# A change to a kernel

A Trainium2 kernel in raw Bass. Each change is traced through the code before it is run; then its result is given, and at the end why.

## The inputs

The reference program's inputs, by name, type and shape:

~~~text
x: float32 [4, 512, 256]
ctx_1024: float32 [4, 64, 256]
L0_attn_q_weight: float32 [256, 16, 16]
L0_attn_v_weight: float32 [256, 16, 16]
L0_attn_out_w: float32 [256, 256]
L0_attn_out_b: float32 [256]
L0_xattn_Wq: float32 [256, 1024]
L0_xattn_bq: float32 [1024]
L0_xattn_Wk: float32 [256, 1024]
L0_xattn_bk: float32 [1024]
L0_xattn_Wv: float32 [256, 1024]
L0_xattn_bv: float32 [1024]
L0_xattn_Wo: float32 [1024, 256]
L0_xattn_bo: float32 [256]
L0_ffn_Ws: float32 [256, 8]
L0_ffn_bs: float32 [8]
L0_ffn_W1: float32 [8, 256, 1024]
L0_ffn_b1: float32 [8, 1024]
L0_ffn_W2: float32 [8, 1024, 256]
L0_ffn_b2: float32 [8, 256]
~~~

## The kernel

This version passes the check below. Parts that the changes do not touch are left out, as marked.

~~~python
def build_program(nc, A, out):
    import concourse.bass as bass
    from concourse import mybir
    from concourse.alu_op_type import AluOpType as ALU
    from contextlib import ExitStack
    import numpy as np
    F32, F32R, BF16 = mybir.dt.float32, mybir.dt.float32r, mybir.dt.bfloat16
    I32, U32 = mybir.dt.int32, mybir.dt.uint32
    ACT = mybir.ActivationFunctionType
    AX = mybir.AxisListType
    P = 128
    T, B, D = A["x"].shape
    ROWS = T * B
    NT = ROWS // P
    NJ = B // P
    MC = D // P
    HS = A["L0_attn_q_weight"].shape[1]
    HD = D // HS
    CB, CK, _ = A["ctx_1024"].shape
    HX = 16
    DK = A["L0_xattn_Wq"].shape[1] // HX
    HK = HX * CK
    NC = HX * DK // P
    E = A["L0_ffn_Ws"].shape[1]
    CAP = ROWS // E
    F = A["L0_ffn_W1"].shape[2]
    FC = F // P
    NH = CAP // P
    PAIRS = [(0, 1), (1, 2), (2, 3), (0, 2), (1, 3), (0, 3)]
    NP = len(PAIRS)
    NBITS = 30
    SEARCHES = NBITS // 2
    EPS = 1e-5
    NV = 5
# ... lines 35 to 37 left out
    xn3_dram = nc.dram_tensor("xn3_rows", (ROWS, D), F32, kind="Internal").ap()
# ... lines 39 to 78 left out
    ctx = ExitStack()
    with ctx:
        sem = lambda name: ctx.enter_context(nc.semaphore(name))
        def region(tensors, stack=None):
            got = [(stack or ctx).enter_context(nc.sbuf_tensor(n, s, d)) for n, s, d in tensors]
            return got if len(got) > 1 else got[0]
        def overlay(*sets):
# ... lines 86 to 89 left out
            for k in order[:-1]:
                with ExitStack() as turn:
                    got[k] = [turn.enter_context(nc.sbuf_tensor(n, s, d)) for n, s, d in sets[k]]
            got[order[-1]] = [ctx.enter_context(nc.sbuf_tensor(n, s, d)) for n, s, d in sets[order[-1]]]
            return [got[k] for k in range(len(sets))]
        ident, mask16 = region([("ident", [P, P], F32), ("mask16", [P, P], F32)])
# ... lines 96 to 99 left out
        bias_cols, b1_cols = region([("bias_cols", [P, 3 * NC], F32), ("b1_cols", [P, E * FC], F32)])
# ... lines 101 to 112 left out
        (X,), (onehot, iota_rep, xg) = overlay(
            [("X", [P, NT, D], F32)],
            [("onehot", [P, 2, P, NT], BF16), ("iota_rep", [P, P, NT], BF16), ("xg", [P, 2, NH, D], F32)])
# ... lines 116 to 122 left out
        (H_hi, H_lo), attn, (W2_hi, W2_lo), (_, W2_raw) = overlay(
            [("H_hi", [P, CB, NC, D], F32R), ("H_lo", [P, CB, NC, D], F32R)],
            [("xn1", [P, T, D], F32), ("xnT", [P, MC, T, P], F32), ("q", [P, 2, T, D], F32),
             ("dif0", [P, NP, D], F32), ("sq", [P, NP, D], F32), ("acc", [P, T, D], F32),
             ("wqa", [P, MC, D], F32), ("wva", [P, MC, D], F32),
             ("owa", [P, MC, D], F32), ("owT", [P, MC, D], F32), ("Nw", [P, MC, D], F32),
             ("MTs", [P, MC, P], F32), ("dist", [P, NP, HS], F32), ("ex", [P, NP, HS], F32),
             ("den", [P, T, HS], F32), ("rden", [P, T, HS], F32),
             ("Wk", [P, MC, HK], F32), ("ctx_sb", [P, 2, D], F32), ("bias_raw", [3 * NC, P], F32),
             ("b1_raw", [E * FC, P], F32),
             ("outb_bc", [P, D], F32), ("Wq", [P, MC, HK], F32)],
            [("W2_hi", [P, 4, FC, D], F32R), ("W2_lo", [P, 4, FC, D], F32R)],
            [("beside2", [P, 4, FC, D], F32), ("W2_raw", [P, 4, FC, D], F32)])
        (xn1, xnT, q, dif0, sq, acc, wqa, wva, owa, owT, Nw, MTs, dist, ex, den, rden, Wk, ctx_sb,
         bias_raw, b1_raw, outb_bc, Wq) = attn
        dif = [dif0[:], Wq[:].rearrange("p a n -> p (a n)")[:, 0:NP * D].rearrange("p (a n) -> p a n", a=NP)]
        (WqT, mixT, _, ctxT, Wv, Wo), late, ffn = overlay(
# ... lines 140 to 153 left out
        prob, xn2, xT_hi, xT_lo, xn3, PT_hi, PT_lo = late
        (xgT_hi, xgT_lo, hbuf, ybuf, keys, thr, trial, base, reached, flags, step_i, cnt, gt, eq,
         rank_gt, rank_eq, ones_f, offs, vals, vals_h, posm, second, list_sb, rest, b2_bc, logits, rowmax) = ffn
        banks = [ctx.enter_context(nc.psum_tensor(f"bank{i}", [P, 512], F32)) for i in range(8)]
        ld_x = [sem(f"ld_x{j}") for j in range(NJ)]
        ld = {n: sem(f"ld_{n}") for n in ("cols", "ctx", "wqa", "attw", "outb", "small", "wq", "wk", "wv")}
        xn3_stored = sem("xn3_stored")
        x2_stored = sem("x2_stored")
        ident_ready, consts_ready, ones_ready = sem("ident_ready"), sem("consts_ready"), sem("ones_ready")
        pool_order, dve_order = sem("pool_order"), sem("dve_order")
        full = [sem(f"full{b}") for b in range(8)]
        cols_ready, ctxT_ready, owT_ready, MT_ready, Nw_ready = (
            sem(n) for n in ("cols_ready", "ctxT_ready", "owT_ready", "MT_ready", "Nw_ready"))
        WqT_ready, bq_placed, kv_ready = (
            sem(n) for n in ("WqT_ready", "bq_placed", "kv_ready"))
        G_hi_ready, G_ready = (sem(n) for n in ("G_hi_ready", "G_ready"))
        V_zeroed, V_ready = (sem(n) for n in ("V_zeroed", "V_ready"))
        H_hi_ready, H_ready = sem("H_hi_ready"), sem("H_ready")
        var1_ready, rstd1_ready, xn1_ready, xnT_ready, q_ready = (
            sem(n) for n in ("var1_ready", "rstd1_ready", "xn1_ready", "xnT_ready", "q_ready"))
        dif_ready, sq_ready, dist_ready, ex_ready, weighted, summed, scaled, mixed, mixT_ready = (
            sem(n) for n in ("dif_ready", "sq_ready", "dist_ready", "ex_ready", "weighted", "summed", "scaled",
                             "mixed", "mixT_ready"))
        xb_ready, x1_ready, var2_ready, rstd2_ready = (
            sem(n) for n in ("xb_ready", "x1_ready", "var2_ready", "rstd2_ready"))
        turns = [("cols", 7, cols_ready, 2), ("ctxT", 4, ctxT_ready, 1)]
        turns += [(f"T0{m}", m, xnT_ready, m + 1) for m in range(MC)]
        turns += [(f"q0{m}", 2 + m, q_ready, m + 1) for m in range(2)]
        turns += [("owT", 5, owT_ready, 1), ("MT", 6, MT_ready, 1), ("WqT0", 7, WqT_ready, 1), ("N", 5, Nw_ready, 1),
                  ("WqT1", 6, WqT_ready, 2), ("WqT2", 7, WqT_ready, 3), ("WqT3", 5, WqT_ready, 4)]
        def chunk_turns(c):
            K_next = [(f"KT{c + 1}", 4, kv_ready, 2 * c + 4)] if c + 1 < NC else []
            return (K_next + [(f"G{c}{m}", 5 + (MC * c + m) % 3, G_ready, MC * c + m + 1) for m in range(MC)]
                    + [(f"VT{c}", 4, V_ready, 2 * c + 2)])
        CHUNKS_AT = {0: (0,), 1: (1,), 2: (2,), 3: (3, 4), 4: (5, 6, 7)}
        def block_turns(what, j):
            bank, by = {"T": (0, xnT_ready), "M": (0, mixT_ready), "q": (2, q_ready), "y": (2, x1_ready)}[what]
            return [(f"{what}{j}{m}", bank + m, by, 2 * j + m + 1) for m in range(2)]
        turns += [("KT0", 4, kv_ready, 2)]
        for s in range(NJ + 1):
            if s + 1 < NJ:
                turns += block_turns("T", s + 1) + block_turns("q", s + 1)
            turns += chunk_turns(CHUNKS_AT[s][0])
            if s >= 1:
                turns += block_turns("M", s - 1) + block_turns("y", s - 1)
            for c in CHUNKS_AT[s][1:]:
                turns += chunk_turns(c)
        part1 = len(turns)
        for c in range(NC):
            turns += [(f"H{c}{m}", (5, 7)[m], H_ready, 2 * c + m + 1) for m in range(2)]
# ... lines 204 to 206 left out
        for what, b, by, count in turns:
# ... lines 208 to 212 left out
        def bank_free(what):
            b, _, before = where[what]
            if before:
                nc.tensor.wait_ge(*before)
            return banks[b]
        def bank_full(eng, what):
            b, n, _ = where[what]
            eng.wait_ge(full[b], n + 1)
            return banks[b]
        def filled(mm, what):
            mm.then_inc(full[where[what][0]], 1)
        block = ctx.enter_context(nc.Block())
        v3 = lambda ap, a: ap.rearrange("p (a n) -> p a n", a=a)
# ... lines 226 to 230 left out
        def sp_part1(sp):
            def load_x(j):
                sp.dma_start(X[:, j::NJ, :], x_rows[:, j::NJ, :]).then_inc(ld_x[j], 16)
            load_x(0)
            sp.dma_start(wqa[:], wq_s).then_inc(ld["wqa"], 16)
            load_x(1)
            sp.dma_start(ctx_sb[:], ctx_rows).then_inc(ld["ctx"], 16)
            sp.dma_start(owa[:], ow_s).then_inc(ld["attw"], 16)
            sp.dma_start(wva[:], wv_s).then_inc(ld["attw"], 16)
            sp.dma_start(Wq[:], chunked(A["L0_xattn_Wq"])).then_inc(ld["wq"], 16)
            sp.dma_start(Wk[:], chunked(A["L0_xattn_Wk"])).then_inc(ld["wk"], 16)
            load_x(2)
            load_x(3)
            sp.dma_start(Wv[:], chunked(A["L0_xattn_Wv"])).then_inc(ld["wv"], 16)
            sp.dma_start(Wo[:], chunked(A["L0_xattn_Wo"])).then_inc(xn3_stored, 16)
        def pool_constants(pool, order):
# ... lines 247 to 253 left out
        def pool_tables(pool, order):
            g = nc.gpsimd
            order(g.memset(mask16[:], 1.0 / HD ** 0.5))
            m16 = mask16[:].rearrange("p (a n) -> p a n", n=HD)
            order(g.affine_select(out=m16, in_=m16, compare_op=ALU.is_ge, fill=0.0, base=0,
                                  pattern=[[-HD, P // HD], [0, HD]], channel_multiplier=1))
            order(g.affine_select(out=m16, in_=m16, compare_op=ALU.is_ge, fill=0.0, base=HD - 1,
                                  pattern=[[HD, P // HD], [0, HD]], channel_multiplier=-1))
            order(g.memset(blk_ones[:], 1.0))
            b16 = blk_ones[:].rearrange("p (a n) -> p a n", n=NT)
            order(g.affine_select(out=b16, in_=b16, compare_op=ALU.is_ge, fill=0.0, base=0,
# ... lines 265 to 280 left out
        def pool_part1(pool, order):
            g = nc.gpsimd
            def inverse_std(tiles, var_ready, n, done):
                pool.wait_ge(var_ready, n)
                order(g.tensor_scalar(rstd[:, tiles], mv[:, tiles, 1], EPS, None, ALU.add))
                k = len(range(*tiles.indices(NT)))
                order(g.tensor_tensor(rstd[:, tiles], rstd[:, tiles], neg_half[:, 0:k], ALU.pow))
                order(g.tensor_tensor(nmean[:, tiles], mv[:, tiles, 0], rstd[:, tiles], ALU.mult))
                g.tensor_scalar(nmean[:, tiles], nmean[:, tiles], -1.0, None, ALU.mult).then_inc(done, 1)
            inverse_std(slice(0, NT, NJ), var1_ready, 1, rstd1_ready)
            pool_tables(pool, order)
            inverse_std(slice(1, NT, NJ), var1_ready, 2, rstd1_ready)
            pool.wait_ge(ld["outb"], 16)
            for s in range(NJ):
                if s >= 1:
                    pool.wait_ge(scaled, s)
                    g.tensor_tensor(acc[:], acc[:], q[:, (s - 1) % 2], ALU.add).then_inc(mixed, 1)
                if s + 2 < NJ:
                    inverse_std(slice(s + 2, NT, NJ), var1_ready, s + 3, rstd1_ready)
                pool.wait_ge(xn1_ready, T * (s + 1))
                g.tensor_tensor(X[:, s::NJ, :], X[:, s::NJ, :],
                                outb_bc[:].unsqueeze(1).to_broadcast([P, T, D]), ALU.add).then_inc(xb_ready, 1)
# ... lines 303 to 309 left out
            inverse_std(slice(NJ - 2, NT, NJ), var2_ready, NJ - 1, rstd2_ready)
            inverse_std(slice(NJ - 1, NT, NJ), var2_ready, NJ, rstd2_ready)
        def pair_sums(eng, w, order):
            order(eng.tensor_tensor(acc[:, 0:2, :], w[:, 0:2, :], w[:, 3:5, :], ALU.add))
            order(eng.tensor_tensor(acc[:, 2:4, :], w[:, 1:3, :], w[:, 3:5, :], ALU.add))
            order(eng.tensor_tensor(acc[:, 1:3, :], acc[:, 1:3, :], w[:, 0:3:2, :], ALU.subtract))
            return eng.tensor_tensor(acc[:, 0:4:3, :], acc[:, 0:4:3, :], w[:, 5:6, :].to_broadcast([P, 2, D]), ALU.add)
        def act_part1(act):
            a = nc.scalar
            def normalise(j):
# ... lines 320 to 326 left out
            def xnT_evac(j):
                for m in range(MC):
                    ps = bank_full(act, f"T{j}{m}")
                    a.activation(xnT[:, m], v3(ps[:], T), ACT.Copy).then_inc(xnT_ready, 1)
            def q_evac(j, *halves):
                if j >= 2:
                    act.wait_ge(mixed, j - 1)
                for m in halves or range(2):
                    ps = bank_full(act, f"q{j}{m}")
                    a.activation(q[:, j % 2, 2 * m:2 * m + 2], v3(ps[:], 2), ACT.Copy).then_inc(q_ready, 1)
            def squares(j):
                act.wait_ge(dif_ready, j + 1)
                if j >= 1:
                    act.wait_ge(dist_ready, j)
                a.activation(sq[:], dif[j % 2], ACT.Square).then_inc(sq_ready, 1)
            def weights_of(j):
                act.wait_ge(dist_ready, j + 1)
                if j >= 1:
                    act.wait_ge(weighted, j)
                a.activation(ex[:], dist[:], ACT.Exp, scale=-1.0 / HD ** 0.5).then_inc(ex_ready, 1)
            def K_evac(c):
                ps = bank_full(act, f"KT{c}")
                if c == 0:
# ... lines 350 to 357 left out
            def K_ahead(c):
                if c + 1 < NC:
                    K_evac(c + 1)
            def V_evac(c):
                ps = bank_full(act, f"VT{c}")
                for h in range(2):
                    s = slice(h * DK, (h + 1) * DK)
                    a.activation(V_bd[s, c, :, h, :], v3(ps[s, 0:CB * CK], CB), ACT.Identity,
                                 bias=bias_cols[s, 2 * NC + c:2 * NC + c + 1]).then_inc(V_ready, 1)
            def G_evac(c):
                for m in range(MC):
                    ps = bank_full(act, f"G{c}{m}")
                    a.activation(G_hi[:, :, m, c * P:(c + 1) * P], v3(ps[:], CB), ACT.Copy,
                                 scale=DK ** -0.5).then_inc(G_hi_ready, 1)
                V_evac(c)
            act.wait_ge(ident_ready, 1)
            a.activation(warm[:], ident[:, 0:1], ACT.Exp)
            for k, name in enumerate(("L0_xattn_bq", "L0_xattn_bk", "L0_xattn_bv")):
# ... lines 376 to 380 left out
            act.dma_start(bs_bc[:], row_broadcast(A["L0_ffn_bs"], E)).then_inc(ld["small"], 16)
            act.dma_start(ws_sb[:], chunked(A["L0_ffn_Ws"])).then_inc(ld["small"], 16)
            act.wait_ge(ld_x[0], 16)
            xnT_evac(0)
            ps = bank_full(act, "ctxT")
            a.activation(ctxT[:], v3(ps[:], MC), ACT.Copy).then_inc(ctxT_ready, 1)
            normalise(1)
            q_evac(0)
            ps = bank_full(act, "owT")
            a.activation(owT[:], v3(ps[:], MC), ACT.Copy).then_inc(owT_ready, 1)
            xnT_evac(1)
            ps = bank_full(act, "cols")
            a.activation(bias_cols[:], ps[:, 0:3 * NC], ACT.Copy).then_inc(cols_ready, 1)
            a.activation(b1_cols[:], ps[:, 32:32 + E * FC], ACT.Copy).then_inc(cols_ready, 1)
            ps = bank_full(act, "N")
            a.activation(Nw[:], v3(ps[:], MC), ACT.Copy).then_inc(Nw_ready, 1)
            squares(0)
            weights_of(0)
            K_evac(0)
            for s in range(NJ + 1):
                if 1 <= s and s + 1 < NJ:
                    xnT_evac(s + 1)
                if 1 <= s < NJ:
                    squares(s)
                if s + 1 < NJ:
                    q_evac(s + 1, 0)
                if 1 <= s < NJ:
                    weights_of(s)
                if s + 1 < NJ:
                    q_evac(s + 1, 1)
                K_ahead(CHUNKS_AT[s][0])
                G_evac(CHUNKS_AT[s][0])
                if s >= 1:
                    for m in range(MC):
                        ps = bank_full(act, f"M{s - 1}{m}")
                        a.activation(mixT[:, m], v3(ps[:], T), ACT.Copy).then_inc(mixT_ready, 1)
                if s + 2 < NJ:
                    normalise(s + 2)
                for c in CHUNKS_AT[s][1:]:
                    K_ahead(c)
                    G_evac(c)
        def dve_part1(dve, order):
            v = nc.vector
            def statistics(j, var_ready):
                for t in range(T):
                    ins = v.bn_stats(stats[:, t * NJ + j, :], X[:, t * NJ + j, :])
                order(ins)
                for t in range(T):
                    ins = v.bn_aggr(mv[:, t * NJ + j, :], stats[:, t * NJ + j, :])
                ins.then_inc(var_ready, 1)
            def low_parts(c):
                for m in range(MC):
                    ps = bank_full(dve, f"G{c}{m}")
                    dve.wait_ge(G_hi_ready, MC * c + m + 1)
                    s = slice(c * P, (c + 1) * P)
                    v.scalar_tensor_tensor(out=G_lo[:, :, m, s], in0=v3(ps[:], CB), scalar=DK ** -0.5,
                                           in1=raw(G_hi[:, :, m, s]), op0=ALU.mult, op1=ALU.subtract).then_inc(G_ready, 1)
            def WqT_evac(k):
                ps = v3(bank_full(dve, f"WqT{k}")[:], 2)
                for c in range(2):
                    ins = v.tensor_scalar(WqT[:, 2 * k + c, 0:D - 1], ps[:, c, 0:D - 1], ps[:, c, D - 1:D], None,
                                          ALU.subtract)
                ins.then_inc(WqT_ready, 1)
            def add_residual(j):
                dve.wait_ge(xb_ready, j + 1)
                for m in range(2):
                    ps = bank_full(dve, f"y{j}{m}")
                    rows = X[:, 2 * m * NJ + j:(2 * m + 1) * NJ + j + 1:NJ, :]
                    v.tensor_tensor(rows, v3(ps[:], 2), rows, ALU.add).then_inc(x1_ready, 1)
            def statistics2(j):
                dve.wait_ge(x1_ready, 2 * (j + 1))
                statistics(j, var2_ready)
            def scale(j):
                dve.wait_ge(summed, j + 1)
                v.tensor_tensor(by_head(acc[:]), by_head(acc[:]),
                                rden[:].rearrange("p a h -> p (a h)").unsqueeze(2).to_broadcast([P, T * HS, HD]),
                                ALU.mult).then_inc(scaled, 1)
            by_head = lambda ap: ap.rearrange("p a (h d) -> p (a h) d", d=HD)
            for j in range(2):
                dve.wait_ge(ld_x[j], 16)
                statistics(j, var1_ready)
            dve.wait_ge(consts_ready, 1)
            v.tensor_copy(trials_i[:], trials_f[:]).then_inc(ones_ready, 1)
            ps = bank_full(dve, "MT")
            v.tensor_tensor(MTs[:], v3(ps[:, 0:MC * P], MC), mask16[:].unsqueeze(1).to_broadcast([P, MC, P]),
                            ALU.mult).then_inc(MT_ready, 1)
            for s in range(NJ + 1):
                if s < NJ:
                    Q, w = q[:, s % 2], dif[s % 2]
                    dve.wait_ge(q_ready, 2 * (s + 1))
                    if s == 1:
                        dve.wait_ge(WqT_ready, NC // 2)
                    v.tensor_tensor(w[:, 0:3], Q[:, 1:4], Q[:, 0:3], ALU.subtract)
                    v.tensor_tensor(w[:, 3:5], Q[:, 2:4], Q[:, 0:2], ALU.subtract)
                    v.tensor_tensor(w[:, 5:6], Q[:, 3:4], Q[:, 0:1], ALU.subtract).then_inc(dif_ready, 1)
                if s == 0:
                    dve.wait_ge(cols_ready, 1)
                    v.tensor_copy(WqT[:, :, D - 1], bias_cols[:, 0:NC]).then_inc(bq_placed, 1)
                    for k in range(NC // 2):
                        WqT_evac(k)
                if 2 <= s < NJ:
                    add_residual(s - 2)
                if 1 <= s < NJ:
                    scale(s - 1)
                if 2 <= s < NJ:
                    statistics2(s - 2)
                if s < NJ:
                    if s + 2 < NJ:
                        dve.wait_ge(ld_x[s + 2], 16)
                        statistics(s + 2, var1_ready)
                    dve.wait_ge(sq_ready, s + 1)
                    if s >= 1:
                        dve.wait_ge(ex_ready, s)
                    v.tensor_reduce(dist[:].rearrange("p a h -> p (a h)"),
                                    sq[:].rearrange("p a (h d) -> p (a h) d", d=HD), AX.X, ALU.add).then_inc(dist_ready, 1)
                    dve.wait_ge(ex_ready, s + 1)
                    v.tensor_tensor(den[:, 0:2], ex[:, 0:2], ex[:, 3:5], ALU.add)
                    order(v.tensor_tensor(den[:, 2:4], ex[:, 1:3], ex[:, 3:5], ALU.add))
                    order(v.tensor_tensor(den[:, 1:3], den[:, 1:3], ex[:, 0:3:2], ALU.add))
                    order(v.tensor_tensor(den[:, 0:4:3], den[:, 0:4:3], ex[:, 5:6].to_broadcast([P, 2, HS]), ALU.add))
                    order(v.tensor_scalar(den[:], den[:], 1.0, None, ALU.add))
                    order(v.reciprocal(rden[:], den[:]))
                    order(v.tensor_scalar(rden[:, 2:4], rden[:, 2:4], -1.0, None, ALU.mult))
                    v.tensor_tensor(by_head(w), by_head(w),
                                    ex[:].rearrange("p a h -> p (a h)").unsqueeze(2).to_broadcast([P, NP * HS, HD]),
                                    ALU.mult).then_inc(weighted, 1)
                low_parts(CHUNKS_AT[s][0])
                if s == NJ - 1:
                    dve.wait_ge(weighted, NJ)
                    dve.wait_ge(full[1], where[f"M{NJ - 2}1"][1] + 1)
                    pair_sums(v, dif[s % 2], order).then_inc(summed, 1)
                    scale(s)
                    dve.wait_ge(scaled, NJ)
                    v.tensor_tensor(acc[:], acc[:], q[:, s % 2], ALU.add).then_inc(mixed, 1)
                if s >= NJ - 1:
                    add_residual(s - 1)
                    statistics2(s - 1)
                for c in CHUNKS_AT[s][1:]:
                    low_parts(c)
        def pe_part1(pe):
            t = nc.tensor
            def xn_transpose(j):
                pe.wait_ge(xn1_ready, T * (j + 1))
                for m in range(MC):
                    ps = bank_free(f"T{j}{m}")
                    for r in range(T):
                        mm = t.transpose(ps[:, r * P:(r + 1) * P], xn1[:, r, m * P:(m + 1) * P], ident[:])
                    filled(mm, f"T{j}{m}")
# ... lines 529 to 553 left out
            def WqT_transpose(k):
                ps = bank_free(f"WqT{k}")
                for c in (2 * k, 2 * k + 1):
                    for m in range(MC):
                        o = (c % 2) * D + m * P
                        mm = t.transpose(ps[:, o:o + P], Wq[:, m, c * P:(c + 1) * P], ident[:])
                filled(mm, f"WqT{k}")
# ... lines 561 to 565 left out
            def K_ahead(c):
                if c + 1 < NC:
                    K_product(c + 1)
            def V_product(c):
                if c == 0:
                    pe.wait_ge(ld["wv"], 16)
                ps = bank_free(f"VT{c}")
                for m in range(MC):
                    mm = t.matmul(ps[:, 0:CB * CK], Wv[:, m, c * P:(c + 1) * P], ctxT[:, m], start=m == 0, stop=m == MC - 1)
                filled(mm, f"VT{c}")
            def G_product(c):
                pe.wait_ge(kv_ready, 2 * (c + 1))
                kT = kv_bd[:, c % 2].rearrange("p b h k -> p (b h k)")
                for m in range(MC):
                    ps = bank_free(f"G{c}{m}")
                    filled(t.matmul(ps[:], WqT[:, c, m * P:(m + 1) * P], kT, start=True, stop=True), f"G{c}{m}")
                V_product(c)
            pe.wait_ge(ident_ready, 1)
            xn_transpose(0)
            pe.wait_ge(ld["ctx"], 16)
            ps = bank_free("ctxT")
            for m in range(MC):
                for k in range(2):
                    o = m * CB * CK + k * P
                    mm = t.transpose(ps[:, o:o + P], ctx_sb[:, k, m * P:(m + 1) * P], ident[:])
            filled(mm, "ctxT")
            pe.wait_ge(ld["wqa"], 16)
            q_product(0)
            pe.wait_ge(ld["attw"], 32)
            ps = bank_free("owT")
            for m in range(MC):
                for k in range(MC):
                    mm = t.transpose(ps[:, m * D + k * P:m * D + (k + 1) * P], owa[:, k, m * P:(m + 1) * P], ident[:])
            filled(mm, "owT")
            ps = bank_free("MT")
            for m in range(MC):
                for k in range(MC):
                    s = slice(m * P, (m + 1) * P)
                    mm = t.matmul(ps[:, s], wva[:, k, s], wqa[:, k, s], start=k == 0, stop=k == MC - 1)
            filled(mm, "MT")
            xn_transpose(1)
            pe.wait_ge(ld["cols"], 64)
            ps = bank_free("cols")
            t.transpose(ps[:, 0:3 * NC], bias_raw[:], ident[0:3 * NC, 0:3 * NC])
            filled(t.transpose(ps[:, 32:32 + E * FC], b1_raw[:], ident[0:E * FC, 0:E * FC]), "cols")
            pe.wait_ge(ld["wq"], 16)
            WqT_transpose(0)
            pe.wait_ge(MT_ready, 1)
            pe.wait_ge(owT_ready, 1)
            ps = bank_free("N")
            for m in range(MC):
                mm = t.matmul(ps[:, m * D:(m + 1) * D], MTs[:, m], owT[:, m], start=True, stop=True)
            filled(mm, "N")
            for k in range(1, NC // 2):
                WqT_transpose(k)
            pe.wait_ge(ld["wk"], 16)
            pe.wait_ge(ctxT_ready, 1)
            K_product(0)
            pe.wait_ge(WqT_ready, NC // 2)
            pe.wait_ge(bq_placed, 1)
            pe.wait_ge(Nw_ready, 1)
            for s in range(NJ + 1):
                if 1 <= s and s + 1 < NJ:
                    xn_transpose(s + 1)
                if s + 1 < NJ:
                    q_product(s + 1)
                K_ahead(CHUNKS_AT[s][0])
                G_product(CHUNKS_AT[s][0])
                if s >= 1:
                    mix_transpose(s - 1)
                    y_product(s - 1)
                for c in CHUNKS_AT[s][1:]:
                    K_ahead(c)
                    G_product(c)
        LEAD_T, LEAD, LAG = 3, 2, 1
        steps = lambda a, b: [At(0, k, NJ) for k in range(a, b)]
        DONE = LAG + 1
        STEPS = steps(-LEAD_T, NT + DONE)
        H_STEPS = STEPS[:LEAD_T + 1]
        H_BEFORE, H_BEFORE_ACT, H_BEFORE_EXP = ((0, 1), (2, 3), (4, 5), (6, 7)), ((0, 1), (2, 3), (5,), (7,)), {-2: 4, -1: 6}
        def run_steps(step, H_chunk=None, H_before=H_BEFORE):
# ... lines 647 to 815 left out
        PLACES = 4
# ... lines 817 to 825 left out
        def half(nth):
            e, j = nth // 4, nth % 4
            W = slice(j, j + 1) if j < 2 else slice((j - 2) * FC // 2, (j - 1) * FC // 2)
# ... lines 829 to 1063 left out
        EXPERTS = [At(0, e, 2) for e in range(-2, E)]
# ... lines 1065 to 1181 left out
        def dve_part4(dve, order):
# ... lines 1183 to 1192 left out
            LOW_AT = [[(2, 3)], [(1, 4)], [(2, 4)], [(1, 5)], [(2, 5), (1, 6)], [(2, 6), (1, 7)], [(2, 7)], []]
# ... lines 1194 to 1273 left out
def kernel(**inputs):
# ... lines 1275 to 1280 left out
    for name, a in inputs.items():
        a = np.ascontiguousarray(a)
        arrays[f"in_{name}"] = a
        A[name] = nc.dram_tensor(f"in_{name}", a.shape, mybir.dt.from_np(a.dtype), kind="ExternalInput").ap()
    out = nc.dram_tensor("out_x", inputs["x"].shape, mybir.dt.float32, kind="ExternalOutput").ap()
# ... lines 1286 to 1288 left out
~~~

## The check

Each version is built for the chip and then run in the instruction-level simulator with its race detector on. The run must end, and the outputs must be finite and agree with the reference within bounds. A version can fail by a data race, a semaphore race, a deadlock, NaN or inf, wrong values, a read of memory that it has not written, or a refusal by the build. The simulator fills memory that was never written with NaN and refuses most reads of bytes that still belong to an earlier tile.

## Change 1, to the kernel above

~~~diff
--- before.py
+++ after.py
@@ -26,7 +26,7 @@
     F = A["L0_ffn_W1"].shape[2]
     FC = F // P
     NH = CAP // P
-    PAIRS = [(0, 1), (1, 2), (2, 3), (0, 2), (1, 3), (0, 3)]
+    PAIRS = [(0, 1), (0, 2), (0, 3), (2, 3), (1, 3), (1, 2)]
     NP = len(PAIRS)
     NBITS = 30
     SEARCHES = NBITS // 2
@@ -126,14 +126,13 @@
              ("dif0", [P, NP, D], F32), ("sq", [P, NP, D], F32), ("acc", [P, T, D], F32),
              ("wqa", [P, MC, D], F32), ("wva", [P, MC, D], F32),
              ("owa", [P, MC, D], F32), ("owT", [P, MC, D], F32), ("Nw", [P, MC, D], F32),
-             ("MTs", [P, MC, P], F32), ("dist", [P, NP, HS], F32), ("ex", [P, NP, HS], F32),
-             ("den", [P, T, HS], F32), ("rden", [P, T, HS], F32),
+             ("MTs", [P, MC, P], F32), ("dist", [P, NP, HS], F32),
              ("Wk", [P, MC, HK], F32), ("ctx_sb", [P, 2, D], F32), ("bias_raw", [3 * NC, P], F32),
              ("b1_raw", [E * FC, P], F32),
              ("outb_bc", [P, D], F32), ("Wq", [P, MC, HK], F32)],
             [("W2_hi", [P, 4, FC, D], F32R), ("W2_lo", [P, 4, FC, D], F32R)],
             [("beside2", [P, 4, FC, D], F32), ("W2_raw", [P, 4, FC, D], F32)])
-        (xn1, xnT, q, dif0, sq, acc, wqa, wva, owa, owT, Nw, MTs, dist, ex, den, rden, Wk, ctx_sb,
+        (xn1, xnT, q, dif0, sq, acc, wqa, wva, owa, owT, Nw, MTs, dist, Wk, ctx_sb,
          bias_raw, b1_raw, outb_bc, Wq) = attn
         dif = [dif0[:], Wq[:].rearrange("p a n -> p (a n)")[:, 0:NP * D].rearrange("p (a n) -> p a n", a=NP)]
         (WqT, mixT, _, ctxT, Wv, Wo), late, ffn = overlay(
@@ -154,12 +153,20 @@
         prob, xn2, xT_hi, xT_lo, xn3, PT_hi, PT_lo = late
         (xgT_hi, xgT_lo, hbuf, ybuf, keys, thr, trial, base, reached, flags, step_i, cnt, gt, eq,
          rank_gt, rank_eq, ones_f, offs, vals, vals_h, posm, second, list_sb, rest, b2_bc, logits, rowmax) = ffn
-        banks = [ctx.enter_context(nc.psum_tensor(f"bank{i}", [P, 512], F32)) for i in range(8)]
+        bank = lambda i: ctx.enter_context(nc.psum_tensor(f"bank{i}", [P, 512], F32))
+        banks = [bank(0), bank(1)]
+        q_banks = ctx.enter_context(nc.psum_tensor("q_banks", [P, T, D], F32))
+        banks += [q_banks[:, 2 * m:2 * m + 2].rearrange("p a n -> p (a n)") for m in range(2)]
+        banks += [bank(i) for i in range(4, 8)]
+        ex = banks[7][:, 0:(NP + 1) * HS].rearrange("p (a h) -> p a h", h=HS)
+        den = banks[7][:, 128:128 + T * HS].rearrange("p (a h) -> p a h", h=HS)
+        rden = banks[7][:, 256:256 + T * HS].rearrange("p (a h) -> p a h", h=HS)
         ld_x = [sem(f"ld_x{j}") for j in range(NJ)]
         ld = {n: sem(f"ld_{n}") for n in ("cols", "ctx", "wqa", "attw", "outb", "small", "wq", "wk", "wv")}
         xn3_stored = sem("xn3_stored")
         x2_stored = sem("x2_stored")
-        ident_ready, consts_ready, ones_ready = sem("ident_ready"), sem("consts_ready"), sem("ones_ready")
+        ident_ready, mask_ready, consts_ready, ones_ready = (
+            sem(n) for n in ("ident_ready", "mask_ready", "consts_ready", "ones_ready"))
         pool_order, dve_order = sem("pool_order"), sem("dve_order")
         full = [sem(f"full{b}") for b in range(8)]
         cols_ready, ctxT_ready, owT_ready, MT_ready, Nw_ready = (
@@ -176,28 +183,39 @@
                              "mixed", "mixT_ready"))
         xb_ready, x1_ready, var2_ready, rstd2_ready = (
             sem(n) for n in ("xb_ready", "x1_ready", "var2_ready", "rstd2_ready"))
-        turns = [("cols", 7, cols_ready, 2), ("ctxT", 4, ctxT_ready, 1)]
+        turns = [("ctxT", 4, ctxT_ready, 1), ("owT", 5, owT_ready, 1), ("MT", 6, MT_ready, 1)]
         turns += [(f"T0{m}", m, xnT_ready, m + 1) for m in range(MC)]
-        turns += [(f"q0{m}", 2 + m, q_ready, m + 1) for m in range(2)]
-        turns += [("owT", 5, owT_ready, 1), ("MT", 6, MT_ready, 1), ("WqT0", 7, WqT_ready, 1), ("N", 5, Nw_ready, 1),
-                  ("WqT1", 6, WqT_ready, 2), ("WqT2", 7, WqT_ready, 3), ("WqT3", 5, WqT_ready, 4)]
-        def chunk_turns(c):
-            K_next = [(f"KT{c + 1}", 4, kv_ready, 2 * c + 4)] if c + 1 < NC else []
-            return (K_next + [(f"G{c}{m}", 5 + (MC * c + m) % 3, G_ready, MC * c + m + 1) for m in range(MC)]
-                    + [(f"VT{c}", 4, V_ready, 2 * c + 2)])
+        turns += [(f"q0{m}", 2 + m, dif_ready, 1) for m in range(2)]
+        turns += [("cols", 7, cols_ready, 2), ("WqT0", 5, WqT_ready, 1), ("WqT1", 6, WqT_ready, 2),
+                  ("N", 4, Nw_ready, 1)]
         CHUNKS_AT = {0: (0,), 1: (1,), 2: (2,), 3: (3, 4), 4: (5, 6, 7)}
+        LOW_PARTS_AT = {0: (), 1: (0, 1), 2: (2,), 3: (3, 4), 4: (5, 6, 7)}
+        def K_turns(c):
+            return [(f"KT{c}", 4, kv_ready, 2 * c + 2)] if c < NC else []
+        def G_turns(c):
+            return [(f"G{c}{m}", 5 + m, G_ready, MC * c + m + 1) for m in range(MC)]
+        def V_turns(c):
+            return [(f"VT{c}", 4, V_ready, 2 * c + 2)]
         def block_turns(what, j):
-            bank, by = {"T": (0, xnT_ready), "M": (0, mixT_ready), "q": (2, q_ready), "y": (2, x1_ready)}[what]
-            return [(f"{what}{j}{m}", bank + m, by, 2 * j + m + 1) for m in range(2)]
-        turns += [("KT0", 4, kv_ready, 2)]
+            bank, by = {"T": (0, xnT_ready), "M": (0, mixT_ready), "q": (2, dif_ready), "y": (0, x1_ready)}[what]
+            return [(f"{what}{j}{m}", bank + m, by, j + 1 if what == "q" else 2 * j + m + 1) for m in range(2)]
+        turns += block_turns("T", 1) + [("WqT2", 5, WqT_ready, 3), ("WqT3", 6, WqT_ready, 4)]
+        turns += block_turns("q", 1) + K_turns(0)
         for s in range(NJ + 1):
-            if s + 1 < NJ:
-                turns += block_turns("T", s + 1) + block_turns("q", s + 1)
-            turns += chunk_turns(CHUNKS_AT[s][0])
+            first, more = CHUNKS_AT[s][0], CHUNKS_AT[s][1:]
+            turns += K_turns(first + 1)
+            if 1 <= s and s + 1 < NJ:
+                turns += block_turns("T", s + 1)
+            turns += G_turns(first)
+            if 1 <= s and s + 1 < NJ:
+                turns += block_turns("q", s + 1)
             if s >= 1:
-                turns += block_turns("M", s - 1) + block_turns("y", s - 1)
-            for c in CHUNKS_AT[s][1:]:
-                turns += chunk_turns(c)
+                turns += block_turns("M", s - 1)
+            turns += V_turns(first)
+            if s >= 1:
+                turns += block_turns("y", s - 1)
+            for c in more:
+                turns += K_turns(c + 1) + G_turns(c) + V_turns(c)
         part1 = len(turns)
         for c in range(NC):
             turns += [(f"H{c}{m}", (5, 7)[m], H_ready, 2 * c + m + 1) for m in range(2)]
@@ -233,14 +251,14 @@
                 sp.dma_start(X[:, j::NJ, :], x_rows[:, j::NJ, :]).then_inc(ld_x[j], 16)
             load_x(0)
             sp.dma_start(wqa[:], wq_s).then_inc(ld["wqa"], 16)
-            load_x(1)
             sp.dma_start(ctx_sb[:], ctx_rows).then_inc(ld["ctx"], 16)
             sp.dma_start(owa[:], ow_s).then_inc(ld["attw"], 16)
             sp.dma_start(wva[:], wv_s).then_inc(ld["attw"], 16)
+            load_x(1)
+            load_x(2)
             sp.dma_start(Wq[:], chunked(A["L0_xattn_Wq"])).then_inc(ld["wq"], 16)
+            load_x(3)
             sp.dma_start(Wk[:], chunked(A["L0_xattn_Wk"])).then_inc(ld["wk"], 16)
-            load_x(2)
-            load_x(3)
             sp.dma_start(Wv[:], chunked(A["L0_xattn_Wv"])).then_inc(ld["wv"], 16)
             sp.dma_start(Wo[:], chunked(A["L0_xattn_Wo"])).then_inc(xn3_stored, 16)
         def pool_constants(pool, order):
@@ -257,8 +275,10 @@
             m16 = mask16[:].rearrange("p (a n) -> p a n", n=HD)
             order(g.affine_select(out=m16, in_=m16, compare_op=ALU.is_ge, fill=0.0, base=0,
                                   pattern=[[-HD, P // HD], [0, HD]], channel_multiplier=1))
-            order(g.affine_select(out=m16, in_=m16, compare_op=ALU.is_ge, fill=0.0, base=HD - 1,
-                                  pattern=[[HD, P // HD], [0, HD]], channel_multiplier=-1))
+            g.affine_select(out=m16, in_=m16, compare_op=ALU.is_ge, fill=0.0, base=HD - 1,
+                            pattern=[[HD, P // HD], [0, HD]], channel_multiplier=-1).then_inc(mask_ready, 1)
+        def pool_more_tables(pool, order):
+            g = nc.gpsimd
             order(g.memset(blk_ones[:], 1.0))
             b16 = blk_ones[:].rearrange("p (a n) -> p a n", n=NT)
             order(g.affine_select(out=b16, in_=b16, compare_op=ALU.is_ge, fill=0.0, base=0,
@@ -290,13 +310,14 @@
             inverse_std(slice(0, NT, NJ), var1_ready, 1, rstd1_ready)
             pool_tables(pool, order)
             inverse_std(slice(1, NT, NJ), var1_ready, 2, rstd1_ready)
+            pool_more_tables(pool, order)
+            for j in range(2, NJ):
+                inverse_std(slice(j, NT, NJ), var1_ready, j + 1, rstd1_ready)
             pool.wait_ge(ld["outb"], 16)
             for s in range(NJ):
                 if s >= 1:
                     pool.wait_ge(scaled, s)
                     g.tensor_tensor(acc[:], acc[:], q[:, (s - 1) % 2], ALU.add).then_inc(mixed, 1)
-                if s + 2 < NJ:
-                    inverse_std(slice(s + 2, NT, NJ), var1_ready, s + 3, rstd1_ready)
                 pool.wait_ge(xn1_ready, T * (s + 1))
                 g.tensor_tensor(X[:, s::NJ, :], X[:, s::NJ, :],
                                 outb_bc[:].unsqueeze(1).to_broadcast([P, T, D]), ALU.add).then_inc(xb_ready, 1)
@@ -310,10 +331,10 @@
             inverse_std(slice(NJ - 2, NT, NJ), var2_ready, NJ - 1, rstd2_ready)
             inverse_std(slice(NJ - 1, NT, NJ), var2_ready, NJ, rstd2_ready)
         def pair_sums(eng, w, order):
-            order(eng.tensor_tensor(acc[:, 0:2, :], w[:, 0:2, :], w[:, 3:5, :], ALU.add))
-            order(eng.tensor_tensor(acc[:, 2:4, :], w[:, 1:3, :], w[:, 3:5, :], ALU.add))
-            order(eng.tensor_tensor(acc[:, 1:3, :], acc[:, 1:3, :], w[:, 0:3:2, :], ALU.subtract))
-            return eng.tensor_tensor(acc[:, 0:4:3, :], acc[:, 0:4:3, :], w[:, 5:6, :].to_broadcast([P, 2, D]), ALU.add)
+            order(eng.tensor_tensor(acc[:, 0:4:3, :], w[:, 0:3:2, :], w[:, 1:4:2, :], ALU.add))
+            order(eng.tensor_tensor(acc[:, 1:3, :], w[:, 5:6, :].to_broadcast([P, 2, D]), w[:, 4:0:-3, :], ALU.add))
+            order(eng.tensor_tensor(acc[:, 0:4:3, :], acc[:, 0:4:3, :], w[:, 2:5:2, :], ALU.add))
+            return eng.tensor_tensor(acc[:, 1:3, :], acc[:, 1:3, :], w[:, 0:4:3, :], ALU.subtract)
         def act_part1(act):
             a = nc.scalar
             def normalise(j):
@@ -343,7 +364,8 @@
                 act.wait_ge(dist_ready, j + 1)
                 if j >= 1:
                     act.wait_ge(weighted, j)
-                a.activation(ex[:], dist[:], ACT.Exp, scale=-1.0 / HD ** 0.5).then_inc(ex_ready, 1)
+                a.activation(ex[:, NP], dist[:, 0], ACT.Exp, scale=-1.0 / HD ** 0.5)
+                a.activation(ex[:, 0:NP], dist[:], ACT.Exp, scale=-1.0 / HD ** 0.5).then_inc(ex_ready, 1)
             def K_evac(c):
                 ps = bank_full(act, f"KT{c}")
                 if c == 0:
@@ -369,7 +391,6 @@
                     ps = bank_full(act, f"G{c}{m}")
                     a.activation(G_hi[:, :, m, c * P:(c + 1) * P], v3(ps[:], CB), ACT.Copy,
                                  scale=DK ** -0.5).then_inc(G_hi_ready, 1)
-                V_evac(c)
             act.wait_ge(ident_ready, 1)
             a.activation(warm[:], ident[:, 0:1], ACT.Exp)
             for k, name in enumerate(("L0_xattn_bq", "L0_xattn_bk", "L0_xattn_bv")):
@@ -381,44 +402,49 @@
             act.dma_start(bs_bc[:], row_broadcast(A["L0_ffn_bs"], E)).then_inc(ld["small"], 16)
             act.dma_start(ws_sb[:], chunked(A["L0_ffn_Ws"])).then_inc(ld["small"], 16)
             act.wait_ge(ld_x[0], 16)
-            xnT_evac(0)
             ps = bank_full(act, "ctxT")
             a.activation(ctxT[:], v3(ps[:], MC), ACT.Copy).then_inc(ctxT_ready, 1)
+            ps = bank_full(act, "owT")
+            a.activation(owT[:], v3(ps[:], MC), ACT.Copy).then_inc(owT_ready, 1)
+            xnT_evac(0)
             normalise(1)
             q_evac(0)
-            ps = bank_full(act, "owT")
-            a.activation(owT[:], v3(ps[:], MC), ACT.Copy).then_inc(owT_ready, 1)
-            xnT_evac(1)
             ps = bank_full(act, "cols")
             a.activation(bias_cols[:], ps[:, 0:3 * NC], ACT.Copy).then_inc(cols_ready, 1)
             a.activation(b1_cols[:], ps[:, 32:32 + E * FC], ACT.Copy).then_inc(cols_ready, 1)
+            squares(0)
             ps = bank_full(act, "N")
             a.activation(Nw[:], v3(ps[:], MC), ACT.Copy).then_inc(Nw_ready, 1)
-            squares(0)
+            xnT_evac(1)
+            normalise(2)
             weights_of(0)
+            q_evac(1)
             K_evac(0)
             for s in range(NJ + 1):
+                first, more = CHUNKS_AT[s][0], CHUNKS_AT[s][1:]
+                K_ahead(first)
                 if 1 <= s and s + 1 < NJ:
                     xnT_evac(s + 1)
                 if 1 <= s < NJ:
                     squares(s)
-                if s + 1 < NJ:
+                G_evac(first)
+                if 1 <= s and s + 1 < NJ:
                     q_evac(s + 1, 0)
                 if 1 <= s < NJ:
                     weights_of(s)
-                if s + 1 < NJ:
+                if 1 <= s and s + 1 < NJ:
                     q_evac(s + 1, 1)
-                K_ahead(CHUNKS_AT[s][0])
-                G_evac(CHUNKS_AT[s][0])
                 if s >= 1:
                     for m in range(MC):
                         ps = bank_full(act, f"M{s - 1}{m}")
                         a.activation(mixT[:, m], v3(ps[:], T), ACT.Copy).then_inc(mixT_ready, 1)
-                if s + 2 < NJ:
+                V_evac(first)
+                if 1 <= s and s + 2 < NJ:
                     normalise(s + 2)
-                for c in CHUNKS_AT[s][1:]:
+                for c in more:
                     K_ahead(c)
                     G_evac(c)
+                    V_evac(c)
         def dve_part1(dve, order):
             v = nc.vector
             def statistics(j, var_ready):
@@ -453,58 +479,74 @@
             def scale(j):
                 dve.wait_ge(summed, j + 1)
                 v.tensor_tensor(by_head(acc[:]), by_head(acc[:]),
-                                rden[:].rearrange("p a h -> p (a h)").unsqueeze(2).to_broadcast([P, T * HS, HD]),
+                                rden.rearrange("p a h -> p (a h)").unsqueeze(2).to_broadcast([P, T * HS, HD]),
                                 ALU.mult).then_inc(scaled, 1)
             by_head = lambda ap: ap.rearrange("p a (h d) -> p (a h) d", d=HD)
-            for j in range(2):
+            def differences(s):
+                Q, w = q[:, s % 2], dif[s % 2]
+                dve.wait_ge(q_ready, 2 * (s + 1))
+                if s == 1:
+                    dve.wait_ge(WqT_ready, NC // 2)
+                v.tensor_tensor(w[:, 0:3], q_banks[:, 1:4], Q[:, 0:1].to_broadcast([P, 3, D]), ALU.subtract)
+                v.tensor_tensor(w[:, 3:5], q_banks[:, 3:4].to_broadcast([P, 2, D]), Q[:, 2:0:-1], ALU.subtract)
+                v.tensor_tensor(w[:, 5:6], q_banks[:, 2:3], Q[:, 1:2], ALU.subtract).then_inc(dif_ready, 1)
+            def distances(s):
+                dve.wait_ge(sq_ready, s + 1)
+                if s >= 1:
+                    dve.wait_ge(ex_ready, s)
+                v.tensor_reduce(dist[:].rearrange("p a h -> p (a h)"),
+                                sq[:].rearrange("p a (h d) -> p (a h) d", d=HD), AX.X, ALU.add).then_inc(dist_ready, 1)
+            def weigh(s):
+                dve.wait_ge(ex_ready, s + 1)
+                for t, first, step in ((0, 0, 1), (1, 4, 1), (2, 1, 2), (3, 2, 1)):
+                    ins = v.tensor_reduce(den[:, t], ex[:, first:first + 2 * step + 1:step].rearrange("p a h -> p h a"),
+                                          AX.X, ALU.add)
+                order(ins)
+                order(v.tensor_scalar(den, den, 1.0, None, ALU.add))
+                order(v.reciprocal(rden, den))
+                v.tensor_scalar(rden[:, 2:4], rden[:, 2:4], -1.0, None, ALU.mult)
+                w = dif[s % 2]
+                v.tensor_tensor(by_head(w), by_head(w),
+                                ex[:, 0:NP].rearrange("p a h -> p (a h)").unsqueeze(2).to_broadcast([P, NP * HS, HD]),
+                                ALU.mult).then_inc(weighted, 1)
+            for j in range(NJ):
                 dve.wait_ge(ld_x[j], 16)
                 statistics(j, var1_ready)
+                if j == 1:
+                    dve.wait_ge(mask_ready, 1)
+                    ps = bank_full(dve, "MT")
+                    v.tensor_tensor(MTs[:], v3(ps[:, 0:MC * P], MC), mask16[:].unsqueeze(1).to_broadcast([P, MC, P]),
+                                    ALU.mult).then_inc(MT_ready, 1)
+            differences(0)
+            dve.wait_ge(cols_ready, 1)
+            v.tensor_copy(WqT[:, :, D - 1], bias_cols[:, 0:NC]).then_inc(bq_placed, 1)
+            WqT_evac(0)
+            distances(0)
+            WqT_evac(1)
+            weigh(0)
+            WqT_evac(2)
+            WqT_evac(3)
             dve.wait_ge(consts_ready, 1)
             v.tensor_copy(trials_i[:], trials_f[:]).then_inc(ones_ready, 1)
-            ps = bank_full(dve, "MT")
-            v.tensor_tensor(MTs[:], v3(ps[:, 0:MC * P], MC), mask16[:].unsqueeze(1).to_broadcast([P, MC, P]),
-                            ALU.mult).then_inc(MT_ready, 1)
-            for s in range(NJ + 1):
-                if s < NJ:
-                    Q, w = q[:, s % 2], dif[s % 2]
-                    dve.wait_ge(q_ready, 2 * (s + 1))
-                    if s == 1:
-                        dve.wait_ge(WqT_ready, NC // 2)
-                    v.tensor_tensor(w[:, 0:3], Q[:, 1:4], Q[:, 0:3], ALU.subtract)
-                    v.tensor_tensor(w[:, 3:5], Q[:, 2:4], Q[:, 0:2], ALU.subtract)
-                    v.tensor_tensor(w[:, 5:6], Q[:, 3:4], Q[:, 0:1], ALU.subtract).then_inc(dif_ready, 1)
-                if s == 0:
-                    dve.wait_ge(cols_ready, 1)
-                    v.tensor_copy(WqT[:, :, D - 1], bias_cols[:, 0:NC]).then_inc(bq_placed, 1)
-                    for k in range(NC // 2):
-                        WqT_evac(k)
+            for s in range(1, NJ + 1):
+                low = LOW_PARTS_AT[s]
                 if 2 <= s < NJ:
                     add_residual(s - 2)
-                if 1 <= s < NJ:
+                if s < NJ:
+                    differences(s)
+                    if s == 1:
+                        low_parts(low[0])
+                        low = low[1:]
                     scale(s - 1)
-                if 2 <= s < NJ:
-                    statistics2(s - 2)
-                if s < NJ:
-                    if s + 2 < NJ:
-                        dve.wait_ge(ld_x[s + 2], 16)
-                        statistics(s + 2, var1_ready)
-                    dve.wait_ge(sq_ready, s + 1)
-                    if s >= 1:
-                        dve.wait_ge(ex_ready, s)
-                    v.tensor_reduce(dist[:].rearrange("p a h -> p (a h)"),
-                                    sq[:].rearrange("p a (h d) -> p (a h) d", d=HD), AX.X, ALU.add).then_inc(dist_ready, 1)
-                    dve.wait_ge(ex_ready, s + 1)
-                    v.tensor_tensor(den[:, 0:2], ex[:, 0:2], ex[:, 3:5], ALU.add)
-                    order(v.tensor_tensor(den[:, 2:4], ex[:, 1:3], ex[:, 3:5], ALU.add))
-                    order(v.tensor_tensor(den[:, 1:3], den[:, 1:3], ex[:, 0:3:2], ALU.add))
-                    order(v.tensor_tensor(den[:, 0:4:3], den[:, 0:4:3], ex[:, 5:6].to_broadcast([P, 2, HS]), ALU.add))
-                    order(v.tensor_scalar(den[:], den[:], 1.0, None, ALU.add))
-                    order(v.reciprocal(rden[:], den[:]))
-                    order(v.tensor_scalar(rden[:, 2:4], rden[:, 2:4], -1.0, None, ALU.mult))
-                    v.tensor_tensor(by_head(w), by_head(w),
-                                    ex[:].rearrange("p a h -> p (a h)").unsqueeze(2).to_broadcast([P, NP * HS, HD]),
-                                    ALU.mult).then_inc(weighted, 1)
-                low_parts(CHUNKS_AT[s][0])
+                    if s >= 2:
+                        statistics2(s - 2)
+                    distances(s)
+                    weigh(s)
+                if s < NJ - 1:
+                    for c in low:
+                        low_parts(c)
+                    continue
+                low_parts(low[0])
                 if s == NJ - 1:
                     dve.wait_ge(weighted, NJ)
                     dve.wait_ge(full[1], where[f"M{NJ - 2}1"][1] + 1)
@@ -512,10 +554,9 @@
                     scale(s)
                     dve.wait_ge(scaled, NJ)
                     v.tensor_tensor(acc[:], acc[:], q[:, s % 2], ALU.add).then_inc(mixed, 1)
-                if s >= NJ - 1:
-                    add_residual(s - 1)
-                    statistics2(s - 1)
-                for c in CHUNKS_AT[s][1:]:
+                add_residual(s - 1)
+                statistics2(s - 1)
+                for c in low[1:]:
                     low_parts(c)
         def pe_part1(pe):
             t = nc.tensor
@@ -574,14 +615,13 @@
                     mm = t.matmul(ps[:, 0:CB * CK], Wv[:, m, c * P:(c + 1) * P], ctxT[:, m], start=m == 0, stop=m == MC - 1)
                 filled(mm, f"VT{c}")
             def G_product(c):
+                pe.wait_ge(WqT_ready, c // 2 + 1)
                 pe.wait_ge(kv_ready, 2 * (c + 1))
                 kT = kv_bd[:, c % 2].rearrange("p b h k -> p (b h k)")
                 for m in range(MC):
                     ps = bank_free(f"G{c}{m}")
                     filled(t.matmul(ps[:], WqT[:, c, m * P:(m + 1) * P], kT, start=True, stop=True), f"G{c}{m}")
-                V_product(c)
             pe.wait_ge(ident_ready, 1)
-            xn_transpose(0)
             pe.wait_ge(ld["ctx"], 16)
             ps = bank_free("ctxT")
             for m in range(MC):
@@ -589,54 +629,60 @@
                     o = m * CB * CK + k * P
                     mm = t.transpose(ps[:, o:o + P], ctx_sb[:, k, m * P:(m + 1) * P], ident[:])
             filled(mm, "ctxT")
-            pe.wait_ge(ld["wqa"], 16)
-            q_product(0)
             pe.wait_ge(ld["attw"], 32)
             ps = bank_free("owT")
             for m in range(MC):
                 for k in range(MC):
                     mm = t.transpose(ps[:, m * D + k * P:m * D + (k + 1) * P], owa[:, k, m * P:(m + 1) * P], ident[:])
             filled(mm, "owT")
+            pe.wait_ge(ld["wqa"], 16)
             ps = bank_free("MT")
             for m in range(MC):
                 for k in range(MC):
                     s = slice(m * P, (m + 1) * P)
                     mm = t.matmul(ps[:, s], wva[:, k, s], wqa[:, k, s], start=k == 0, stop=k == MC - 1)
             filled(mm, "MT")
-            xn_transpose(1)
+            xn_transpose(0)
+            q_product(0)
             pe.wait_ge(ld["cols"], 64)
             ps = bank_free("cols")
             t.transpose(ps[:, 0:3 * NC], bias_raw[:], ident[0:3 * NC, 0:3 * NC])
             filled(t.transpose(ps[:, 32:32 + E * FC], b1_raw[:], ident[0:E * FC, 0:E * FC]), "cols")
             pe.wait_ge(ld["wq"], 16)
             WqT_transpose(0)
+            WqT_transpose(1)
             pe.wait_ge(MT_ready, 1)
             pe.wait_ge(owT_ready, 1)
             ps = bank_free("N")
             for m in range(MC):
                 mm = t.matmul(ps[:, m * D:(m + 1) * D], MTs[:, m], owT[:, m], start=True, stop=True)
             filled(mm, "N")
-            for k in range(1, NC // 2):
-                WqT_transpose(k)
+            xn_transpose(1)
+            WqT_transpose(2)
+            WqT_transpose(3)
+            q_product(1)
             pe.wait_ge(ld["wk"], 16)
             pe.wait_ge(ctxT_ready, 1)
             K_product(0)
-            pe.wait_ge(WqT_ready, NC // 2)
             pe.wait_ge(bq_placed, 1)
-            pe.wait_ge(Nw_ready, 1)
             for s in range(NJ + 1):
+                first, more = CHUNKS_AT[s][0], CHUNKS_AT[s][1:]
+                K_ahead(first)
                 if 1 <= s and s + 1 < NJ:
                     xn_transpose(s + 1)
-                if s + 1 < NJ:
+                G_product(first)
+                if 1 <= s and s + 1 < NJ:
                     q_product(s + 1)
-                K_ahead(CHUNKS_AT[s][0])
-                G_product(CHUNKS_AT[s][0])
                 if s >= 1:
                     mix_transpose(s - 1)
+                V_product(first)
+                if s >= 1:
+                    pe.wait_ge(Nw_ready, 1)
                     y_product(s - 1)
-                for c in CHUNKS_AT[s][1:]:
+                for c in more:
                     K_ahead(c)
                     G_product(c)
+                    V_product(c)
         LEAD_T, LEAD, LAG = 3, 2, 1
         steps = lambda a, b: [At(0, k, NJ) for k in range(a, b)]
         DONE = LAG + 1
~~~

### Trace

1. Hunks in order.
- `PAIRS` is reordered; NP stays 6.
- `ex`, `den`, `rden` leave the `attn` SBUF set.
- Banks 2 and 3 become views of `q_banks` [P,T,D]. `ex`, `den`, `rden` become slices of bank 7; `mask_ready` is new.
- `turns`: G moves to banks 5 and 6, y to 0 and 1, N to 4. The q banks are freed by `dif_ready`.
- SP loads are reordered.
- The Pool tables are split; `inverse_std` 2 and 3 move up.
- `pair_sums` is rewritten.
- ACT writes a seventh `ex` row; its queue is reordered and V_evac separated.
- DVE gets `differences`, `distances`, `weigh` and a new order.
- PE is reordered, with the WqT wait moved into `G_product`.

2. Shapes. G reshapes 512 columns as CB groups of P, so CB is 4; `2*D` filling a WqT bank gives D = 256. MC = 2, T = 4, NC = 8 and NJ = 4 fit the tables. `mask16` suggests HD = HS = 16. `q_banks` is 4 x 256 x 4 = 4096 B, exactly two banks, so the total remains eight. In bank 7 `ex` takes 7 x 16 = 112 columns, `den` 128:192, `rden` 256:320; they are disjoint.

3. Do the pair formulas agree? `w[:, 0:3]` is q1-q0, q2-q0, q3-q0. `w[:, 3:5]` is q3 minus `Q[:, 2:0:-1]`, giving (2,3) and (1,3). Row 5 is q2-q1. This is the new PAIRS.
- acc0 = w0+w1+w2 and acc3 = w2+w3+w4.
- acc1 = w5+w4-w0, because `w[:, 4:0:-3]` names rows 4 and 1.
- acc2 = w5+w1-w3.

Rows 2 and 3 come out as q_t minus the others; `rden[:, 2:4]` times -1 restores the sign.
The denominators read rows 0,1,2; 4,5,6; 1,3,5; 2,3,4. Row 6 is the extra copy of pair 0, so token 1 gets (1,3), (1,2), (0,1). All four are right. Row 6 is written by `a.activation(ex[:, NP], dist[:, 0]...` before the activation that increments `ex_ready`.

4. Operand legality. The Trainium skill on PSUM allows a VectorE instruction at most one tensor input from PSUM. `differences` takes `q_banks` and SBUF `Q`; the weighting takes `w` and `ex`; `scale` takes `acc` and `rden`; the reductions have one input. Each has one. Writes are F32. Pool's visible operands `acc`, `q`, `w` are SBUF. Backward steps lie in a later dim, inside one partition. `q_banks[:, 1:4]` crosses a bank; the advanced-details page of the Trainium skill says one instruction may read several banks.

5. Bank 7: can ACT write `ex` while DVE uses `den` or `rden`? For j = 0, PE's cols transposes precede ACT's two evacuations, then `weights_of(0)`. `weigh(0)` waits `ex_ready` 1. For j = 1, ACT waits `dist_ready` 2 and `weighted` 1; `distances(1)` stands behind `scale(0)` in the DVE FIFO, so the rden read is done. j = 3 repeats this with `scale(2)`. The line `act.wait_ge(dist_ready, j + 1)` closes it.

6. The next user of bank 7 is H01, whose table entry waits only for `cols_ready` 2. Can PE write there under `scale(3)`? PE's last part-1 work includes mix_transpose(3), whose body is not printed; it consumes acc. That value is final at `mixed` 4, which DVE increments after `dve.wait_ge(scaled, NJ)`. With that dependency, in-order H work comes after the last rden read. The unseen wait carries this point.

7. `rden` lost its `order` on the negation. `scale(s)` waits `summed`; for s < 3 Pool must first see the weighted result, and `weighted` is incremented by the later multiply in the DVE queue. For s = 3, `dve.wait_ge(weighted, NJ)` is printed. The four den reductions end in `order(ins)`, covering the scalar add. The multiply itself reads `ex`, not rden.

8. q banks. q0 fills both; `q_evac(0)` makes `q_ready` 2; `differences(0)` then reads and makes `dif_ready` 1; q1 waits that. q2 waits 2 and q3 waits 3. ACT's reads finish before differences, which needs both halves: no two engines meet there. In SBUF, `q_evac(2)` waits `mixed` 1, the last read of slot 0. `differences(2)` overwrites dif0 after `scale(0)` waited `summed` 1, so Pool's read is finished.

9. Turns against PE order.
- Banks 0/1: T0, T1, T2, M0, y0, T3, M1, y1, M2, y2, M3, y3.
- Bank 4: ctxT, N, K0, K1, V0, K2, V1, up to K7, V6, V7.
- Bank 5: owT, WqT0, WqT2, then G. Bank 6: MT, WqT1, WqT3, then G.

The PE code gives these orders. G00 and G01 also require `WqT_ready` 3 and 4, so loss of the old blanket wait leaves no unplaced weights; `bq_placed` remains.
In xnT, T1 is issued after q0, T2 after q1, T3 after q2, so each evacuation follows the earlier matmul reads.

10. Startup deadlock? DVE statistics 0 and 1 need loads only. MT needs PE's first products and `mask_ready`, which Pool gives after inverse 0. PE runs T0 and q0 afterwards. ACT normalises block 1 after inverse 1, evacuates q0, cols, then waits `dif_ready` 1. DVE reaches `differences(0)` after all loads, then WqT0 and `distances(0)`. ACT passes N, T1, `normalise(2)` (Pool has var1 3) and weights; DVE passes WqT1, `weigh(0)`, WqT2, WqT3. No edge returns.

11. Middle and last trips. At s = 1 PE's G1 needs `low_parts(0)`; DVE runs that between `differences(1)` and `scale(0)`, before waiting on Pool. ACT can issue squares(1), then G1; q2's evacuation needs `mixed` 1 from `scale(0)`, which follows. At s = 2, T3 needs y0 evacuated: `add_residual(0)` comes first. At s = 3, G3 needs `low_parts(2)` from s = 2, then `pair_sums` waits M2, which needs `mixed` 3 after `scale(2)`. Low parts 5, 6, 7 surround y3 as PE produces them. The order closes without a cycle.

12. Removed waits and moved tables. mask16's last write now carries `mask_ready`, and DVE waits it. consts_ready is incremented in unseen lines that now run before Pool's main loop. Statistics 2 and 3 read X before Pool's bias add, because that add waits xn1, which needs rstd. Attn shrinks 896 B; the overlaid H writes come after the attn consumers by step 6's chain, apart from Pool's last read of `outb_bc`, which DVE waits for through `xb_ready`.

13. Weighing. No fault follows from printed lines. The riskiest new access is ex/den/rden in bank 7 shared by two engines, closed by `dist_ready` on each trip; remaining doubt lies in mix_transpose's wait, omitted normalise, K_evac and Pool lines, and slicing of bank views. The forecast is a pass.

Verdict before the run: it passes the check (chance of passing: 80 in 100).

### Result

The version passed the check. It also gave the right result on a Trainium2 chip.

## Why change 1 passed

A near version failed with a data race:

~~~text
PsumBankConflict: PSUM bank conflict (core 0): PE WRITE(bank7) and the earlier Activation WRITE(bank7) both use PSUM bank 7, partitions 0-31, and nothing orders them: the earlier instruction is Activation instruction #34 and engine PE is only synchronized with Activation instructions through #28.
Prior Instruction I-718 : ACT Activation out=[dt.float32@bank7_set:[[512, 128], [1, 96]]] in=[dt.float32@dist_set:[[96, 128], [1, 96]], 0, -0.25, 0] func=ActivationFunctionType.Exp  update:S[ex_ready]++1
[cut]
~~~

From that version to this one:

~~~diff
--- before.py
+++ after.py
@@ -187,5 +187,6 @@
         turns += [(f"T0{m}", m, xnT_ready, m + 1) for m in range(MC)]
         turns += [(f"q0{m}", 2 + m, dif_ready, 1) for m in range(2)]
-        turns += [("cols", 7, cols_ready, 2), ("WqT0", 5, WqT_ready, 1), ("WqT1", 6, WqT_ready, 2)]
+        turns += [("cols", 7, cols_ready, 2), ("WqT0", 5, WqT_ready, 1), ("WqT1", 6, WqT_ready, 2),
+                  ("N", 4, Nw_ready, 1)]
         CHUNKS_AT = {0: (0,), 1: (1,), 2: (2,), 3: (3, 4), 4: (5, 6, 7)}
         LOW_PARTS_AT = {0: (), 1: (0, 1), 2: (2,), 3: (3, 4), 4: (5, 6, 7)}
@@ -200,5 +201,5 @@
             return [(f"{what}{j}{m}", bank + m, by, j + 1 if what == "q" else 2 * j + m + 1) for m in range(2)]
         turns += block_turns("T", 1) + [("WqT2", 5, WqT_ready, 3), ("WqT3", 6, WqT_ready, 4)]
-        turns += block_turns("q", 1) + [("N", 7, Nw_ready, 1)] + K_turns(0)
+        turns += block_turns("q", 1) + K_turns(0)
         for s in range(NJ + 1):
             first, more = CHUNKS_AT[s][0], CHUNKS_AT[s][1:]
@@ -413,10 +414,10 @@
             a.activation(b1_cols[:], ps[:, 32:32 + E * FC], ACT.Copy).then_inc(cols_ready, 1)
             squares(0)
+            ps = bank_full(act, "N")
+            a.activation(Nw[:], v3(ps[:], MC), ACT.Copy).then_inc(Nw_ready, 1)
             xnT_evac(1)
             normalise(2)
             weights_of(0)
             q_evac(1)
-            ps = bank_full(act, "N")
-            a.activation(Nw[:], v3(ps[:], MC), ACT.Copy).then_inc(Nw_ready, 1)
             K_evac(0)
             for s in range(NJ + 1):
@@ -651,8 +652,4 @@
             WqT_transpose(0)
             WqT_transpose(1)
-            xn_transpose(1)
-            WqT_transpose(2)
-            WqT_transpose(3)
-            q_product(1)
             pe.wait_ge(MT_ready, 1)
             pe.wait_ge(owT_ready, 1)
@@ -661,4 +658,8 @@
                 mm = t.matmul(ps[:, m * D:(m + 1) * D], MTs[:, m], owT[:, m], start=True, stop=True)
             filled(mm, "N")
+            xn_transpose(1)
+            WqT_transpose(2)
+            WqT_transpose(3)
+            q_product(1)
             pe.wait_ge(ld["wk"], 16)
             pe.wait_ge(ctxT_ready, 1)
~~~

The easiest break is bank 7. `ex`, `den` and `rden` live there, but the turn table orders only PE products: a product there waits for the previous tenant's evacuation, not for `weights_of`.

The near version listed `("N", 7, Nw_ready, 1)`, so the product N waited for `cols_ready` 2. ACT queued `weights_of(0)` after the cols evacuation and before N's evacuation. Nothing made PE wait for the exponentials. The message names the pair: a PE write to bank 7 and ACT instruction #34, an Exp with 96 columns, which is `ex[:, 0:NP]` with 6 x 16. PE was synchronized with ACT only through #28. The message calls this an unordered conflict; the Trainium skill's PSUM page says two engines on one bank and quadrant at once raise `PSUM_COLLISION`.

This version lists `("N", 4, Nw_ready, 1)`. N follows ctxT in bank 4, behind `ctxT_ready` 1, and KT0 follows it behind `Nw_ready` 1. After cols, no part-1 product uses bank 7. ACT's own evacuation of cols is followed by `squares(0)`, whose `sq_ready` `distances(0)` waits for before it raises the `dist_ready` that the first `ex` write waits for. Later `ex` writes wait for `dist_ready`, which DVE raises behind `scale`. H01 still has only `cols_ready` 2 in the table, so its order comes through the last mix, likely by a wait in the left-out `mix_transpose`.

The trace in hindsight. The forecast was right. Steps 5, 6 and 9 decided it: they put N in bank 4 between ctxT and K0, and leave H01 as the next PE user of bank 7. Step 6 rested on the left-out `mix_transpose`; step 7's case for s < 3 rested on left-out Pool lines; step 12 rested on the unseen `consts_ready` increment. The pass settles these doubts for the simulator run, and the slicing of bank views too; the chip run also gave the right result. The trace did not single out N's move away from bank 7 as the point most easily lost.

To carry over. When scratch tiles move into a PSUM bank that a turn table also hands to matmuls, check every later product in that bank for a wait, or a chain of waits, that covers the scratch accesses too, because the table picks its wait only by the previous listed tenant.
